# A change to a kernel

A Trainium2 kernel in Tile. Each change is traced through the code before it is run; then its result is given, and at the end why.

## The inputs

The reference program's inputs, by name, type and shape:

~~~text
x: float32 [4, 512, 128]
ctx_1024: float32 [4, 77, 128]
condB_tau: float32 [4]
fside_BxS2_0: float32 [4, 77]
condB_pt: float32 [4]
_lenS2: int32 [4]
L0_xcond_Wq: float32 [128, 128]
L0_xcond_bq: float32 [128]
L0_xcond_Wk: float32 [128, 128]
L0_xcond_bk: float32 [128]
L0_xcond_Wv: float32 [128, 128]
L0_xcond_bv: float32 [128]
L0_xcond_Wo: float32 [128, 128]
L0_xcond_bo: float32 [128]
L0_ffn_ln_gamma: float32 [128]
L0_ffn_ln_beta: float32 [128]
L0_ffn_Wr: float32 [8, 128]
L0_ffn_W12: float32 [8, 1024, 128]
L0_ffn_W3: float32 [8, 128, 512]
L1_xcond_Wq: float32 [128, 128]
L1_xcond_bq: float32 [128]
L1_xcond_Wk: float32 [128, 128]
L1_xcond_bk: float32 [128]
L1_xcond_Wv: float32 [128, 128]
L1_xcond_bv: float32 [128]
L1_xcond_Wo: float32 [128, 128]
L1_xcond_bo: float32 [128]
L1_ffn_w1: float32 [512, 128]
L1_ffn_conv_w: float32 [512, 1, 3]
L1_ffn_conv_b: float32 [512]
L1_ffn_w2: float32 [128, 512]
L2_xcond_W_a: float32 [128, 128]
L2_xcond_W_c: float32 [128, 256]
L2_ffn_Wqkv: float32 [6, 128, 3072]
L2_ffn_q_scale: float32 [6, 64]
L2_ffn_k_scale: float32 [6, 64]
L2_ffn_Wo: float32 [6, 1024, 128]
L2_ffn_ln_g: float32 [6, 128]
L2_ffn_ln_b: float32 [6, 128]
L2_ffn_W1: float32 [6, 128, 682]
L2_ffn_b1: float32 [6, 682]
L2_ffn_W2: float32 [6, 341, 128]
L2_ffn_b2: float32 [6, 128]
L3_xcond_Wq: float32 [128, 128]
L3_xcond_bq: float32 [128]
L3_xcond_Wk: float32 [128, 128]
L3_xcond_bk: float32 [128]
L3_xcond_Wv: float32 [128, 128]
L3_xcond_bv: float32 [128]
L3_xcond_Wo: float32 [128, 128]
L3_xcond_bo: float32 [128]
L3_ffn_Wg: float32 [8, 128]
L3_ffn_W1: float32 [8, 128, 512]
L3_ffn_b1: float32 [8, 512]
L3_ffn_W2: float32 [8, 512, 128]
L3_ffn_b2: float32 [8, 128]
~~~

## The kernel

This version passes the check below. Parts that the changes do not touch are left out, as marked.

~~~python
import math
from contextlib import ExitStack, contextmanager
import numpy as np
import concourse.bass as bass
import concourse.tile as tile
from concourse import mybir
from concourse._compat import with_exitstack
F32 = mybir.dt.float32
BF16 = mybir.dt.bfloat16
I32 = mybir.dt.int32
U32 = mybir.dt.uint32
AF = mybir.ActivationFunctionType
ALU = mybir.AluOpType
AX = mybir.AxisListType
B, S, D, SK = 4, 512, 128, 77
NT = S // 128
NTT = B * NT
H, DK = 16, 8
E, FF = 8, 512
NFC = FF // 128
DEPTH, LH, LD, WIN = 6, 16, 64, 32
INNER = LH * LD
DI = 341
# ... lines 24 to 29 left out
ROW = D + 2
CH_W = [128, 128, DI - 256]
C_ID, C_TRI, C_ONE = 0, 128, 256
# ... lines 33 to 44 left out
R_LG, R_LB, R_B2 = 8, 14, 20
R_E1 = 26
R_B1 = 58
N_ROWS = R_B1 + 36
def constants():
# ... lines 50 to 74 left out
    scale = base.astype(np.float64)[None, :] ** power.astype(np.float64)[:, None]
    scale = np.concatenate([scale, scale], -1)
# ... lines 77 to 103 left out
        self.t, self.taker, self.users, self.left, self.bank = None, None, [], 0, None
    def view(self, *shape, dtype=None):
        t = self.t if dtype is None else self.t.bitcast(dtype)
        v = t[: shape[0], : int(np.prod(shape[1:]))]
        if len(shape) == 3:
            v = v.rearrange("p (a b) -> p a b", b=shape[2])
        elif len(shape) == 4:
            v = v.rearrange("p (a b c) -> p a b c", b=shape[2], c=shape[3])
        return v
class Piece:
    def __init__(self, run, after, takes, uses, cost):
        self.run, self.after, self.takes, self.uses, self.cost = run, after, takes, uses, cost
        self.next, self.path, self.end = [], 0, None
class Plan:
# ... lines 118 to 121 left out
    def bank(self):
        return Slot()
    def buf(self, pool, shape, dtype, name, k=2):
        ring = self.rings.setdefault(name, [])
        ring.append(Slot(lambda: pool.tile(shape, dtype, name=name, bufs=k), ring, k))
        return ring[-1]
    def add(self, run, after=(), takes=(), uses=(), **cost):
        after = [p for p in after if p is not None]
        for s in takes:
            if s.ring is not None:
                i = s.ring.index(s)
                after += [s.ring[i - 1].taker] if i else []
                after += s.ring[i - s.k].users if i >= s.k else []
        for s in uses:
            after.append(s.taker)
        p = Piece(run, list(dict.fromkeys(after)), list(takes), list(uses), cost)
        for s in list(takes) + list(uses):
            s.users.append(p)
            s.left += 1
        for s in takes:
            s.taker = p
        for a in p.after:
            a.next.append(p)
        self.pieces.append(p)
        return p
    def run(self):
        for p in reversed(self.pieces):
            p.path = min(p.cost.values()) + max((n.path for n in p.next), default=0)
        clock = dict.fromkeys(self.engines, 0)
        free = dict.fromkeys(range(8), 0)
        waiting = {p: len(p.after) for p in self.pieces}
        ready = [p for p in self.pieces if not waiting[p]]
        while ready:
            best, reserved = None, 0
            for p in sorted(ready, key=lambda p: -p.path):
                start = max((a.end for a in p.after), default=0)
                n = sum(s.ring is None for s in p.takes)
                if n:
                    if len(free) - reserved < n:
                        reserved = max(reserved, n)
                        continue
                    start = max(start, sorted(free.values())[n - 1])
                    reserved = max(reserved, n)
                e = min(p.cost, key=lambda e: max(start, clock[e]) + p.cost[e])
                start = max(start, clock[e])
                if best is None or start < best[0]:
                    best = start, p, e
            if best is None:
                raise ValueError("no piece can start")
            start, p, e = best
            ready.remove(p)
            for s in p.takes:
                if s.ring is None:
                    s.bank = min(free, key=lambda k: free[k])
                    del free[s.bank]
                    s.t = self.new_bank(s.bank)
                else:
                    s.t = s.make()
            clock[e] = start + p.cost[e]
            p.end = clock[e] + self.LAG[e]
            p.run(self.engines[e])
            for s in p.takes + p.uses:
                s.left -= 1
                if not s.left and s.bank is not None:
                    free[s.bank] = max(q.end for q in s.users)
            for q in p.next:
                waiting[q] -= 1
                if not waiting[q]:
                    ready.append(q)
        if any(p.end is None for p in self.pieces):
            raise ValueError("pieces are left")
@with_exitstack
def tile_kernel(ctx: ExitStack, tc: tile.TileContext, A: dict, out: bass.AP):
    nc = tc.nc
    V, G, SC, PE, DMA = nc.vector, nc.gpsimd, nc.scalar, nc.tensor, nc.sync
    cpool = ctx.enter_context(tc.tile_pool(name="const", bufs=1))
    xpool = ctx.enter_context(tc.tile_pool(name="x", bufs=1))
    small = ctx.enter_context(tc.tile_pool(name="small", bufs=4))
    lnp = ctx.enter_context(tc.tile_pool(name="ln", bufs=2))
# ... lines 201 to 203 left out
    def banks():
        phases[0] += 1
        name = f"ps{phases[0]}"
        with tc.tile_pool(name=name, bufs=1, space=bass.MemoryType.PSUM) as p:
# ... lines 208 to 210 left out
        return homes["one"].tile([128, 512], F32, tag=f"b{k}", bufs=1, name=f"ps_{k}")
# ... lines 212 to 214 left out
        plan = Plan(engines, new_bank)
# ... lines 216 to 229 left out
    def p_tr(*shape):
        return psum(shape, "tr", 2)
# ... lines 232 to 239 left out
    def copy(e, dst, src):
        (e.copy if e is SC else e.tensor_copy)(dst, src)
# ... lines 242 to 245 left out
    ident = cst[:, C_ID : C_ID + 128]
# ... lines 247 to 250 left out
    def three_terms(dst, src, pool, shape, V=V):
# ... lines 252 to 283 left out
    XL = ["L0", "L1", "L3"]
# ... lines 285 to 291 left out
    with banks(), tc.tile_pool(name="prep", bufs=1) as prep:
# ... lines 293 to 321 left out
        t = p_tr(128, 4, D)
        for j in range(4):
            PE.transpose(t[:, j], wraw[:, j], ident)
        evac(wT[:, :4], t)
        t = p_tr(128, 8)
        PE.transpose(t, rows, ident[:8, :8])
        for a, z in ((0, 2), (6, 8)):
            V.tensor_copy(cols[:, a:z], t[:, a:z])
        t = p_tr(128, 2, E)
        for j in range(2):
            PE.transpose(t[:, j], rraw[:, j], ident[:E, :E])
        evac(wr, t)
    def later_weights(plan, pool):
        raw = [plan.buf(pool, [128, 8, D], F32, "raw12") for _ in range(3)]
        rows = plan.buf(pool, [N_ROWS, D], F32, "rows", 1)
        src = [A[f"{n}_xcond_W{m}"] for n in XL[1:] for m in "qkvo"]
        src += [A["L2_xcond_W_a"]] + [A["L2_xcond_W_c"][:, D * k : D * k + D] for k in range(2)]
        for g, r in enumerate(raw):
            bank, n = plan.bank(), min(4, NW - 4 - 4 * g)
            def load(e, g=g, r=r, n=n):
                for j in range(n):
                    e.dma_start(r.t[:, j], src[4 * g + j])
            def flip(e, r=r, n=n, bank=bank):
                for j in range(n):
                    e.transpose(bank.view(128, 4, D)[:, j], r.t[:, j], ident)
            def out(e, g=g, n=n, bank=bank):
                copy(e, wT[:, 4 * g + 4 : 4 * g + 4 + n], bank.view(128, 4, D)[:, :n])
            p = plan.add(load, takes=[r], Q=50 * n)
            p = plan.add(flip, [p], takes=[bank], uses=[r], PE=15 * n)
            plan.add(out, [p], uses=[bank], S=60, V=69)
        bank = plan.bank()
        def blank(e):
            e.memset(rows.t, 0.0)
        def load(e):
            rs = rows.t
            for i in (1, 2):
                vectors(e, rs, i)
            e.dma_start(rs[R_LG : R_LG + DEPTH], A["L2_ffn_ln_g"])
            e.dma_start(rs[R_LB : R_LB + DEPTH], A["L2_ffn_ln_b"])
            e.dma_start(rs[R_B2 : R_B2 + DEPTH], A["L2_ffn_b2"])
            e.dma_start(rs[R_E1 : R_E1 + 32], A["L3_ffn_b1"].rearrange("e (c p) -> (e c) p", p=128))
            for c in range(6):
                off, w = (c // 3) * DI + (c % 3) * 128, CH_W[c % 3]
                e.dma_start(
                    rs[R_B1 + c * DEPTH : R_B1 + (c + 1) * DEPTH, :w], A["L2_ffn_b1"][:, off : off + w]
                )
            e.dma_start(cst[:, C_TRIG:C_TOK], A["cst"][:, C_TRIG:C_TOK])
        def flip(e):
            e.transpose(bank.view(128, N_ROWS), rows.t, ident[:N_ROWS, :N_ROWS])
        def out(e):
            for a, z in ((2, 6), (8, N_ROWS)):
                copy(e, cols[:, a:z], bank.view(128, N_ROWS)[:, a:z])
        p = plan.add(blank, takes=[rows], G=30)
        p = plan.add(load, [p], uses=[rows], Q=500)
        p = plan.add(flip, [p], takes=[bank], uses=[rows], PE=20)
        plan.add(out, [p], uses=[bank], S=45, V=40)
    def col(r):
        return cols[:, r : r + 1]
    tables = ctx.enter_context(tc.tile_pool(name="tables", bufs=1, space=bass.MemoryType.DRAM))
    sent, back = [], []
    for i, cap in enumerate((CAP0, CAP3, CAP3)):
        n = -(-E * cap // 128)
        sent.append(tables.tile([128 * n, ROW], F32, name=f"sent{i}"))
    for i in range(2):
        back.append(tables.tile([2 * NTT * 128, D], F32, name=f"back{i}"))
    def clear(pool, i):
        t = pool.tile([128, NT, D], F32, name="xn")
# ... lines 389 to 400 left out
    def moments(src):
        st = small.tile([128, NT, 6], F32, name="ln_st")
        mv = small.tile([128, NT, 2], F32, name="ln_mv")
        for t in range(NT):
            V.bn_stats(st[:, t], src[:, t])
        for t in range(NT):
            V.bn_aggr(mv[:, t], st[:, t])
        rs = small.tile([128, NT], F32, name="ln_rs")
        G.tensor_scalar(rs, mv[:, :, 1], 1e-5, None, ALU.add)
        G.tensor_tensor(rs, rs, mhalf[:, :NT], ALU.pow)
        return mv, rs
    def layernorm(dst, src, found=None):
        mv, rs = found or moments(src)
        for t in range(NT):
# ... lines 415 to 427 stand in the diff
            if twice:
                e.tensor_scalar(rs.t, mv.t[:, :, 1], 1.0 + 1e-5, 1e-10, ALU.mult, ALU.add)
            else:
# ... lines 431 to 446 stand in the diff
        def transposes(e):
            s = src()
            for t in range(NT):
                e.transpose(bank.view(*shape, dtype=dtype)[:, t], s[:, t], ident if idt is None else idt)
        def out(e):
            (evacuate or copy)(e, dst.t, bank.view(*shape, dtype=dtype))
        p = plan.add(transposes, after, takes=[bank], PE=cost)
        if evacuate:
            return plan.add(out, [p], takes=[dst], uses=[bank], S=79), p
        return plan.add(out, [p], takes=[dst], uses=[bank], S=59, V=69), p
    def to_features(src):
        t = p_tr(128, NT, 128)
        for i in range(NT):
            PE.transpose(t[:, i], src[:, i], ident)
# ... lines 461 to 467 left out
    def open_cross(es):
        pool = es.enter_context(tc.tile_pool(name="cross", bufs=1))
        cross["vpad"] = pool.tile([SK, B, H // 4, 4, 32], F32, name="vpad")
        cross["onep"] = pool.tile([SK, 16, 32], F32, name="onep")
        cross["km"] = pool.tile([128, B, 4, SK], F32, name="km")
        cross["maxes"] = [pool.tile([128, NT, 4, 32], F32, name=f"maxes{j}") for j in range(2)]
        cross["blank"] = False
# ... lines 475 to 488 left out
    def context(plan, pool, i, after=()):
# ... lines 490 to 494 left out
        def keys(e):
            e.matmul(kb.view(128, B, SK), wk, ctxT, start=True, stop=True)
        def biased(e):
            for b in range(B):
                e.tensor_scalar(
                    kT.t[:, b], kb.view(128, B, SK)[:, b], col(R_BK[i]), tau[:, b : b + 1],
                    ALU.add, ALU.mult,
                )
        def values(e):
            r = slice(32 * i, 32 * i + 1)
# ... lines 505 to 508 left out
        p = plan.add(keys, after, takes=[kb], PE=60)
        k = plan.add(biased, [p], takes=[kT], uses=[kb], V=100)
        done = []
        for g in range(4):
            def masked(e, g=g):
                e.tensor_scalar(km[:, :, g], kT.t, cst[:, C_HM + g : C_HM + g + 1], None, ALU.mult)
            done.append(plan.add(masked, [k], uses=[kT], V=48, G=104))
        p = plan.add(values, after, takes=[vb], PE=180)
        for g in range(4):
            def spread(e, g=g):
                t = vb.view(SK, B, D).rearrange("p b (j g d) -> p b j g d", g=4, d=DK)
                copy(e, vpad[:, :, :, g, DK * g : DK * g + DK], t[:, :, :, g])
            done.append(plan.add(spread, [p] + blank[:1], uses=[vb], V=29, S=34))
        return done + blank[1:]
    def cross_attention(plan, wp, i, keys, start):
        wq, wo = wT[:, 4 * i], wT[:, 4 * i + 3]
        vpad, onep, km, maxes = (cross[n] for n in ("vpad", "onep", "km", "maxes"))
        quads = [slice(32 * j, 32 * j + 32) for j in range(4)]
        turned, last = [], []
        for b in range(B):
            xn = plan.buf(wp, [128, NT, D], F32, "xa_n")
            p = norm(plan, b, start[b], xn, "xa")
            xnT = plan.buf(wp, [128, NT, 128], F32, "xa_t")
            p, q = features(plan, lambda xn=xn: xn.t, [p], xnT)
            xn.users.append(q)
            bank, qT = plan.bank(), plan.buf(wp, [128, S], F32, "qT", 3)
            def queries(e, bank=bank, xnT=xnT):
                e.matmul(bank.view(128, S), wq, xnT.t.rearrange("p a b -> p (a b)"), start=True, stop=True)
            def biased(e, bank=bank, qT=qT):
                SC.activation(qT.t, bank.view(128, S), AF.Identity, bias=col(R_BQ[i]))
            p = plan.add(queries, [p], takes=[bank], uses=[xnT], PE=88)
            p = plan.add(biased, [p], takes=[qT], uses=[bank], S=69)
            found = []
            for tt in range(NT):
# ... lines 543 to 555 left out
                for j in range(4):
# ... lines 557 to 560 left out
                    after = [p, turned[b - 2]] if b > 1 else [p]
                    found.append(plan.add(largest, after, uses=[got[j]], V=43))
            def twice(e, b=b):
# ... lines 564 to 586 left out
            for g in range(4):
# ... lines 588 to 595 left out
                es = []
# ... lines 597 to 637 left out
            def out(e, shares=shares, bank=bank):
                copy(e, shares.t, bank.view(128, S))
# ... lines 640 to 668 left out
        at = rp.tile([128, NT], F32, name="t2at")
        V.tensor_reduce(at, c, AX.X, ALU.max)
        return c, at
    class Routing:
# ... lines 673 to 682 left out
            self.before = rp.tile([128, nk, E], F32, name="before", bufs=1)
# ... lines 684 to 694 left out
        def row(self, plan, b, after):
# ... lines 696 to 703 left out
            def scaled(e, dst, src):
                e.activation(dst, src, AF.Identity, scale=col(R_GAM), bias=col(R_BET))
            p, _ = features(
                plan, lambda: rows[:, :, 0, :D], [p], xT, evacuate=None if self.apart else scaled
            )
            gates, pr, m = plan.bank(), buf(full, "p"), buf([128, NT], "pm")
# ... lines 710 to 784 left out
            for k in range(2):
                for tt in range(NT):
# ... lines 787 to 791 left out
                    after = [p, doubled, self.sent] + self.cleared
# ... lines 793 to 798 left out
            def out(e):
                e.tensor_copy(self.all1, bank.view(128, E))
# ... lines 801 to 817 left out
    def experts(plan, wp, tables, results, cap, after, turn_in, hidden, down, arrived, all1=None):
# ... lines 819 to 847 left out
        for e0 in range(E):
# ... lines 849 to 868 left out
            for i in range(0, ni, 4):
                bank, part = plan.bank(), size[i : i + 4]
                n = sum(part)
                def flip(e, i=i, part=part, bank=bank, xe=xe):
                    for j, m in enumerate(part):
                        e.transpose(
                            bank.t[:, 128 * j : 128 * j + m], xe.t[:m, i + j, :D], ident[:m, :m]
                        )
                def out(e, i=i, n=n, bank=bank, xT=xT):
                    (turn_in or copy)(e, xT.t[:, 128 * i : 128 * i + n], bank.t[:, :n])
# ... lines 879 to 886 left out
            done = []
# ... lines 888 to 891 left out
            for i, m in enumerate(size):
                bank = plan.bank()
                def product(e, e0=e0, i=i, m=m, bank=bank, hT=hT):
                    down(e, e0, bank.view(128, D)[:m], hT.t[:, :, 128 * i : 128 * i + m])
# ... lines 896 to 921 left out
    def bit_weights(plan, mp, wp):
        w1, w2 = (wp.tile([128, NFC, 128], F32, name=f"bw{k}", bufs=1) for k in range(2))
# ... lines 924 to 930 left out
        row = plan.buf(wp, [128, FF], F32, "cbrow", 1)
# ... lines 932 to 939 left out
        loaded = plan.add(load, takes=[row], Q=200)
        done = [plan.add(magics, G=30, V=20)]
# ... lines 942 to 967 left out
        for j in range(3):
# ... lines 969 to 972 left out
            def flip(e, bank=bank, wj=wj):
                for c in range(NFC):
                    e.transpose(bank.view(128, NFC, 128)[:, c], wj.t[:, c], ident)
            def out(e, j=j, bank=bank):
                copy(e, w1T[:, j], bank.view(128, FF))
# ... lines 978 to 980 left out
        bank = plan.bank()
# ... lines 982 to 987 left out
        done.append(plan.add(out2, [p], uses=[bank], S=59, V=69))
        return done, w1T, w2T, cb, out_scale, magic
    def bit_ffn(plan, wp, weights, start):
        done, w1T, w2T, cb, out_scale, magic = weights
        last = []
        for b in range(B):
            xn = plan.buf(wp, [128, NT, D], F32, "bx_n")
# ... lines 995 to 1019 left out
            def flip(e, xn=xn, bank=bank):
                for t in range(NT):
                    e.transpose(bank.view(128, NT, 128)[:, t], xn.t[:, t], ident)
            def out(e, xqT=xqT, bank=bank):
                copy(e, xqT.t[:, 1 : S + 1], bank.view(128, S))
# ... lines 1025 to 1028 left out
            for tt in range(NT):
# ... lines 1030 to 1072 left out
                def flip(e, hq=hq, tb=tb):
                    for c in range(NFC):
                        e.transpose(tb.view(128, NFC, 128, dtype=BF16)[:, c], hq.t[:, c], identb)
                def turned(e, hqT=hqT, tb=tb):
                    copy(e, hqT.t, tb.view(128, NFC, 128, dtype=BF16))
                def down(e, hqT=hqT, ob=ob):
                    for c in range(NFC):
                        e.matmul(
                            ob.view(128, D), hqT.t[:, c], w2T[:, c],
                            start=(c == 0), stop=(c == NFC - 1),
                        )
# ... lines 1084 to 1093 left out
    def window_tables(plan, kp, wp):
        pt = kp.tile([128, B], F32, name="pt")
        leni = kp.tile([128, B], I32, name="leni")
        end, st, pe = (kp.tile([128, B], F32, name=n) for n in ("end", "st", "pe"))
# ... lines 1098 to 1102 left out
        bank = plan.bank()
# ... lines 1104 to 1121 left out
        def keys(e):
# ... lines 1123 to 1129 left out
        done = [plan.add(bell, [p], S=46)]
        q = plan.add(keys, takes=[bank], PE=60)
        done.append(plan.add(kept, [p, q], uses=[bank], V=48))
        return done, wk, neg, gauss
    def window_attention(plan, wp, tables, start):
        done, wk, neg, gauss = tables
        full = [128, NT, SK]
        last = []
        for b in range(B):
            xn, xnT = (plan.buf(wp, [128, NT, D], F32, n) for n in ("wa_n", "wa_t"))
# ... lines 1140 to 1184 left out
            def out(e, cb=cb, cT=cT):
                copy(e, cT.t, cb.view(128, NT, 128))
            def final(e, fb=fb, cT=cT, xnT=xnT):
                t = fb.view(128, NT, D)
                for tt in range(NT):
                    e.matmul(t[:, tt], cT.t[:, tt], wT[:, 13], start=True, stop=False)
                    e.matmul(t[:, tt], xnT.t[:, tt], wT[:, 14], start=False, stop=True)
# ... lines 1192 to 1197 left out
            p = plan.add(final, [p], takes=[fb], uses=[cT, xnT], PE=185)
            p = plan.add(tanh, [p], takes=[y], uses=[fb], S=60)
            last.append(plan.add(residual, [p], uses=[y], V=69, G=130))
        return last
    def first_part(kept):
        with ExitStack() as es:
            pool = lambda name, bufs=2: es.enter_context(tc.tile_pool(name=name, bufs=bufs))
# ... lines 1205 to 1208 left out
            with tc.tile_pool(name="xw0", bufs=2) as wp, planned() as plan:
                keys = context(plan, wp, 0)
                done = cross_attention(plan, wp, 0, keys, [[]] * B)
                fill, send, send_back = clear(lnp, 0)
# ... lines 1213 to 1216 left out
                for b in range(B):
                    R.row(plan, b, [done[b]])
                for e0 in range(E):
                    raw, raw3 = (plan.buf(wp, [128, 8, D], F32, "raw12"), plan.buf(wp, [128, FF], F32, "raw3"))
                    def load(e, e0=e0, raw=raw, raw3=raw3):
                        e.dma_start(raw.t, A["L0_ffn_W12"][e0].rearrange("(c p) d -> p c d", p=128))
                        e.dma_start(raw3.t, A["L0_ffn_W3"][e0])
                    loaded = plan.add(load, keys, takes=[raw, raw3], Q=350)
                    for g in range(3):
                        bank = plan.bank()
                        def flip(e, g=g, raw=raw, raw3=raw3, bank=bank):
                            for j in range(4):
                                src = raw.t[:, 4 * g + j] if g < 2 else raw3.t[:, 128 * j : 128 * j + 128]
                                e.transpose(bank.view(128, 4, 128)[:, j], src, ident)
                        def out(e, e0=e0, g=g, bank=bank):
                            dst = w12[:, e0, 4 * g : 4 * g + 4] if g < 2 else w3[:, e0]
                            copy(e, dst, bank.view(128, 4, 128))
                        p = plan.add(flip, [loaded], takes=[bank], uses=[raw if g < 2 else raw3], PE=58)
                        plan.add(out, [p], uses=[bank], S=60, V=69)
            kp = kept()
            with tc.tile_pool(name="m0w", bufs=2) as wp, planned() as plan:
                def turn_in(e, dst, t):
                    e.activation(dst, t, AF.Identity, scale=col(R_GAM), bias=col(R_BET))
                def hidden(plan, e0, c, hT, xT, at, after, first_):
# ... lines 1241 to 1246 left out
                    def times(e):
                        e.tensor_tensor(hT.t[:, c, at], u.view(128, n), hT.t[:, c, at], ALU.mult)
                    p = plan.add(
                        products, after, takes=[g, u] + ([hT] if first_ else []),
# ... lines 1251 to 1253 left out
                    return plan.add(times, [p], uses=[u, hT], V=48)
                def down(e, e0, t, h):
                    for c in range(NFC):
                        e.matmul(t, h[:, c], w3[:, e0, c], start=(c == 0), stop=(c == NFC - 1))
                sends, issued = experts(
                    plan, wp, sent[:1], back[0], CAP0, [], turn_in, hidden, down, R.issued
                )
                weights = bit_weights(plan, kp, wp)
                tables_ = window_tables(plan, kp, wp)
                context(plan, wp, 1, sends[-5].after)
            return issued, weights, tables_
    def middle_part(issued, weights, tables_, Y):
        with ExitStack() as es:
            yp = es.enter_context(tc.tile_pool(name="y0", bufs=2))
            wp = es.enter_context(tc.tile_pool(name="xw1", bufs=2))
            with planned() as plan:
                start = collect(plan, yp, back[0], issued, [])
                last = cross_attention(plan, wp, 1, [], start)
                last = bit_ffn(plan, wp, ([],) + weights[1:], [[p] for p in last])
                last = window_attention(plan, wp, ([],) + tables_[1:], last)
                for b in range(B):
                    xn, bank = plan.buf(wp, [128, NT, D], F32, "y_n", 1), plan.bank()
                    p = norm(plan, b, [last[b]], xn, "yn")
                    def flip(e, xn=xn, bank=bank):
                        for t in range(NT):
                            e.transpose(bank.view(128, NT, 128)[:, t], xn.t[:, t], ident)
                    def low(e, b=b, bank=bank):
                        copy(e, Y[b][0:64, 0:S], bank.view(128, S)[0:64])
                    def high(e, b=b, bank=bank):
                        copy(e, Y[b][64:128, 1 : S + 1], bank.view(128, S)[64:128])
# ... lines 1284 to 1290 stand in the diff
            w1 = yp.tile([128, E, FF], F32, name="w1")
            w2 = yp.tile([128, E, NFC, D], F32, name="w2")
            b2 = yp.tile([128, E, D], BF16, name="b2")
# ... lines 1294 to 1300 stand in the diff
                    row = plan.buf(wp, [128, D], F32, "b2f")
                    def load(e, e0=e0, row=row):
                        e.dma_start(w1[:, e0], A["L3_ffn_W1"][e0])
                        e.dma_start(w2[:, e0], A["L3_ffn_W2"][e0].rearrange("(c p) d -> p c d", p=128))
                        e.dma_start(row.t, A["L3_ffn_b2"][e0].partition_broadcast(128))
                    def terms(e, e0=e0, row=row):
                        three_terms(b2[:, e0], row.t, wp, [128, D], e)
                    p = plan.add(load, keys, takes=[row], Q=250)
                    plan.add(terms, [p], uses=[row], V=120)
                all1 = R.totals(plan)
            with tc.tile_pool(name="m3w", bufs=2) as wp, planned() as plan:
                def hidden(plan, e0, c, hT, xT, at, after, first_):
                    g, n = plan.bank(), at.stop - at.start
                    def product(e):
                        e.matmul(
                            g.view(128, n), w1[:, e0, 128 * c : 128 * c + 128], xT.t[:, at],
                            start=True, stop=True,
                        )
                    def gelu(e):
                        e.activation(
                            hT.t[:, c, at], g.view(128, n), AF.Gelu, bias=col(R_E1 + NFC * e0 + c)
                        )
                    p = plan.add(
                        product, after, takes=[g] + ([hT] if first_ else []),
                        uses=[xT] + ([] if first_ else [hT]), PE=49,
                    )
                    return plan.add(gelu, [p], uses=[g, hT], S=49)
                def down(e, e0, t, h):
                    m = h.shape[-1]
                    e.matmul(t, first[0:32, :m], b2[0:32, e0], start=True, stop=False)
                    for c in range(NFC):
                        e.matmul(t, h[:, c], w2[:, e0, c], start=False, stop=(c == NFC - 1))
                sends, issued = experts(
                    plan, wp, sent[1:], back[1], CAP3, [], None, hidden, down, R.issued,
                    (R.all1, None),
                )
                last = collect(plan, wp, back[1], issued, sends)
                for b in range(B):
# ... lines 1339 to 1345 stand in the diff
            wp = es.enter_context(tc.tile_pool(name="lw", bufs=2))
            qp = es.enter_context(tc.tile_pool(name="lq", bufs=2))
            tp = es.enter_context(tc.tile_pool(name="lt", bufs=2))
            vp = es.enter_context(tc.tile_pool(name="lv", bufs=3))
            swapped = {}
            def pair(tag):
                t = homes["pair"].tile([128, 2, 512], F32, tag=tag, bufs=1, name=f"ps_{tag}")
                return t
            def add_y(b, t, bias=None):
                for r, o in ((slice(0, 64), 0), (slice(64, 128), 1)):
                    dst = Y[b][r, o : o + S]
                    if bias is None:
                        V.tensor_tensor(dst, t[r], dst, ALU.add)
                    else:
                        V.scalar_tensor_tensor(dst, t[r], bias[r], dst, ALU.add, ALU.add)
            class Tile:
                def __init__(self, i, b, tt):
                    self.i, self.b, self.tt = i, b, tt
                    self.rot, self.raw, self.ss = {}, {}, None
            def load(i):
                W = A["L2_ffn_Wqkv"][i]
                w = []
                for j in range(4):
                    t = wp.tile([128, 512], F32, name="wqk", bufs=8)
                    DMA.dma_start(t, W[:, 512 * j : 512 * j + 512])
                    w.append(t)
                wv = wp.tile([128, 2, 512], F32, name="wv")
                for x0 in range(2):
                    DMA.dma_start(
                        wv[:, x0].rearrange("p (k d) -> p k d", d=LD),
                        W[:, 2 * INNER :].rearrange("p (k x d) -> p x k d", x=2, d=LD)[:, x0],
# ... lines 1377 to 1385 stand in the diff
                DMA.dma_start(w2[: CH_W[2], 2], A["L2_ffn_W2"][i][256:DI])
                qs = wp.tile([128, 2, LD], F32, name="qs")
                DMA.dma_start(qs[:, 0], A["L2_ffn_q_scale"][i].partition_broadcast(128))
                DMA.dma_start(qs[:, 1], A["L2_ffn_k_scale"][i].partition_broadcast(128))
                return w, wv, wo, w1, w2, qs
            def tables(qs):
                tabs = wp.tile([128, 4, NT, LD], F32, name="tabs")
                for j in range(4):
                    o = C_TRIG + j * NT * LD
                    src = cst[:, o : o + NT * LD].rearrange("p (t d) -> p t d", d=LD)
                    if j % 2 == 0:
                        G.tensor_tensor(
                            tabs[:, j], src, bc(qs[:, j // 2], [128, NT, LD], 1), ALU.mult
                        )
                    else:
                        for x0 in range(2):
                            a, z = slice(32 * x0, 32 * x0 + 32), slice(32 - 32 * x0, 64 - 32 * x0)
                            G.tensor_tensor(
                                tabs[:, j, :, a], src[:, :, a],
# ... lines 1405 to 1407 left out
            def queries_or_keys(T, kind, c):
# ... lines 1409 to 1411 left out
                lhs = Y[b][:, 128 * tt : 128 * tt + 128]
                t = p_mm(128, 8, LD)
                PE.matmul(t, lhs, T.w[2 * kind + c], start=True, stop=True)
                sq = tp.tile([128, 8, LD], F32, name="sq")
                SC.activation(sq, t, AF.Square)
                T.raw[kind, c] = t, sq
            def rotate(T, kind, c):
                tt = T.tt
                t, sq = T.raw.pop((kind, c))
                a = tp.tile([128, 8, LD], F32, name="rc", bufs=6)
                V.tensor_tensor(a, t, bc(T.tabs[:, 2 * kind, tt], [128, 8, LD], 1), ALU.mult)
                r = tp.tile([128, 8, LD], F32, name="rs")
# ... lines 1424 to 1435 left out
            def normalise(T):
# ... lines 1437 to 1441 left out
                SC.activation(y, ss, AF.Ln, scale=-2.0)
                SC.activation(y, y, AF.Exp, scale=-0.5)
# ... lines 1444 to 1450 left out
            def turned(T, kind):
# ... lines 1452 to 1457 left out
                for c in range(2):
                    SC.copy(
# ... lines 1460 to 1466 left out
            def values(T, x0):
# ... lines 1468 to 1475 left out
                t = p_tr(128, 8, LD)
                src = Y[b] if x0 == 0 else swapped[b]
                PE.matmul(t, src[:, 128 * tt : 128 * tt + 128], T.wv[:, x0], start=True, stop=True)
# ... lines 1479 to 1489 left out
            def scores(T):
                T.banks = pair("sc").rearrange("p z (k d) -> p z k d", d=64)
                for w in range(4):
                    for z in range(2):
                        r = slice(64 * (z ^ (w // 2)), 64 * (z ^ (w // 2)) + 64)
# ... lines 1495 to 1499 left out
                for k in range(LH // 2):
                    for w in range(4):
                        for z in range(2):
                            r = slice(64 * (z ^ (w // 2)), 64 * (z ^ (w // 2)) + 64)
# ... lines 1504 to 1508 left out
            def softmax(T):
                P = tp.tile([128, LH // 2, 2, LD], F32, name="P", bufs=1)
# ... lines 1511 to 1517 left out
                SC.activation(T.P, T.P, AF.Exp, scale=8.0)
            def probabilities(T):
                T.PT = tp.tile([128, LH // 2, 128], F32, name="PT", bufs=1)
                for g in range(2):
                    SC.copy(T.PT[:, 4 * g : 4 * g + 4], to_features(T.P[:, 4 * g : 4 * g + 4]))
            def average(T, g):
                if g == 0:
                    T.attn = tp.tile([128, LH // 2, 2, LD], F32, name="attn", bufs=1)
                T.means = pair("av")[:, :, : 4 * LD + 4].rearrange("p x (k d) -> p x k d", d=LD + 1)
                for k in range(4):
                    for w in range(4):
                        for x0 in range(2):
                            r = slice(64 * (x0 ^ (w // 2)), 64 * (x0 ^ (w // 2)) + 64)
# ... lines 1531 to 1543 left out
            def attended(T):
                flat = T.attn.rearrange("p k x d -> p k (x d)")
                T.aT = tp.tile([128, LH // 2, 128], F32, name="aT", bufs=1)
                for g in range(2):
                    SC.copy(T.aT[:, 4 * g : 4 * g + 4], to_features(flat[:, 4 * g : 4 * g + 4]))
# ... lines 1549 to 1553 left out
            def residual(T):
                t = T.out
                for r, o in ((slice(0, 64), 0), (slice(64, 128), 1)):
                    dst = Y[T.b][r, 128 * T.tt + o : 128 * T.tt + o + 128]
                    V.tensor_tensor(dst, t[r], dst, ALU.add)
            def ff_moments(F):
                F.t = pair("sc")[:, 0].rearrange("p (a b) -> p a b", b=128)
                for tt in range(NT):
                    PE.transpose(F.t[:, tt], Y[F.b][:, 128 * tt : 128 * tt + 128], ident)
                F.xn = lnp.tile([128, NT, D], F32, name="xn")
                SC.copy(F.xn, F.t)
                F.found = moments(F.xn)
            def ff_norm(F):
                layernorm(F.xn, F.xn, F.found)
            def ff_turn(F):
                t = pair("sc")[:, 0]
                for tt in range(NT):
                    PE.transpose(t[:, 128 * tt : 128 * tt + 128], F.xn[:, tt], ident)
                F.xnT = lnp.tile([128, S], F32, name="xnT")
# ... lines 1573 to 1579 stand in the diff
                    n, o = CH_W[c], DI + 128 * c
                    PE.matmul(t[:n, j], F.w1[:, o : o + n], F.xnT, start=True, stop=True)
                for j, c in enumerate(chunks):
                    n = CH_W[c]
                    SC.activation(
                        F.h[:n, c], t[:n, j], AF.Gelu, bias=col(R_B1 + (3 + c) * DEPTH + F.i)[:n]
                    )
            def ff_up(F, *chunks):
                t = pair("sc")
                for j, c in enumerate(chunks):
                    n, o = CH_W[c], 128 * c
                    PE.matmul(t[:n, j], F.w1[:, o : o + n], F.xnT, start=True, stop=True)
                for j, c in enumerate(chunks):
                    n = CH_W[c]
                    V.scalar_tensor_tensor(
                        F.h[:n, c], t[:n, j], col(R_B1 + c * DEPTH + F.i)[:n], F.h[:n, c],
                        ALU.add, ALU.mult,
                    )
            def ff_down(F):
                t = pair("sc")[:, 0]
                for c in range(3):
                    n = CH_W[c]
                    PE.matmul(t, F.w2[:n, c], F.h[:n, c], start=(c == 0), stop=(c == 2))
                add_y(F.b, t, col(R_B2 + F.i))
            def swap(b):
                t = tp.tile([128, S], F32, name="yw")
                SC.copy(
                    t.rearrange("p (t x d) -> p t x d", t=NT, x=2)[:, :, ::-1],
                    Y[b][:, 0:S].rearrange("p (t x d) -> p t x d", t=NT, x=2),
                )
                swapped[b] = t
            def ff_stage(F, phase, second):
                F.w1, F.w2 = loaded[F.i][3:5]
                if phase == 0 and not second:
                    ff_moments(F)
                elif phase == 1:
                    ff_gate(F, 0, 1) if second else ff_turn(F)
                elif phase == 2 and second:
                    ff_up(F, 0, 1)
                elif phase == 2:
                    ff_gate(F, 2)
                    SC.preload_act_table_set(EXP_LN)
                elif phase == 3:
                    ff_down(F) if second else ff_up(F, 2)
            tiles = [Tile(i, b, tt) for i in range(DEPTH) for b in range(B) for tt in range(NT)]
            rows = [Tile(i, b, 0) for i in range(DEPTH) for b in range(B)]
            loaded = {0: load(0)}
# ... lines 1627 to 1633 stand in the diff
                m, phase = divmod(n - 6, 4)
                F = rows[m] if 0 <= m < len(rows) else None
                if T:
                    if n % 16 == 7 and T.i + 1 < DEPTH:
                        loaded[T.i + 1] = load(T.i + 1)
                    if n == 4:
                        fill, send, send_back = clear(lnp, 1)
                        fill(G)
                        send(DMA)
                        send_back(DMA)
                    if n % 16 == 15 and T.i + 1 < DEPTH:
                        tabs[T.i + 1] = tables(loaded[T.i + 1][5])
                    T.before = tiles[n - 1] if T.tt else None
                    T.w, T.wv, T.wo = loaded[T.i][:3]
# ... lines 1648 to 1654 left out
                if F:
                    ff_stage(F, phase, False)
# ... lines 1657 to 1678 left out
                if T and T.tt == NT - 1 and n + 1 < len(tiles):
                    swap(tiles[n + 1].b)
                if T1:
                    scores(T1)
                if T:
                    rotate(T, 1, 1)
                if T:
                    normalise(T)
                if T1:
                    softmax(T1)
                if T2:
                    project_out(T2)
                    residual(T2)
                if F and phase == 0:
                    ff_norm(F)
                if T:
                    values(T, 0)
# ... lines 1696 to 1710 stand in the diff
            G.memset(y[64:128, 0:1], 0.0)
            Y.append(y)
        with ExitStack() as es:
# ... lines 1714 to 1723 stand in the diff
    nc = bacc.Bacc("TRN2", target_bir_lowering=False, num_devices=1)
    arrays, A = {}, {}
    for name, a in {**inputs, "cst": constants()}.items():
        a = np.ascontiguousarray(a)
        key = f"in_{name.strip('_')}_dram"
        arrays[key] = a
        A[name] = nc.dram_tensor(key, a.shape, mybir.dt.from_np(a.dtype), kind="ExternalInput").ap()
    out = nc.dram_tensor("out_0_dram", (B, S, D), F32, kind="ExternalOutput").ap()
    with tile.TileContext(nc) as tc:
        tile_kernel(tc, A, out)
    r = run_bass_kernel_spmd(nc, [arrays], core_ids=[0])
    return r.results[0]["out_0_dram"]
~~~

## The check

Each version is built for the chip and then run in the instruction-level simulator with its race detector on. The run must end, and the outputs must be finite and agree with the reference within bounds. A version can fail by a data race, a semaphore race, a deadlock, NaN or inf, wrong values, a read of memory that it has not written, or a refusal by the build. The simulator fills memory that was never written with NaN and refuses most reads of bytes that still belong to an earlier tile. Tile gives a tile its slot at its first write; tiles of one tag take their slots in the order in which the code first writes them, while other ready work may be reordered; a deadlock over slots is found when the kernel is built. The race detector takes semaphore waits and drains, with what follows from them, as order. Queue order serves between TensorE's matmuls and transposes, except in the row-tile case below; on another engine it does not order a compute instruction's write after an earlier compute instruction's read, whatever the distance. It also counts as data races, when nothing orders them, two engines on one PSUM bank and 32-partition quadrant, reads included; two matmuls from different row tiles of one tiling mode into one bank and quadrant; and two Pool instructions in which different Q7 cores both read or both write the same 16 partitions, the cores being counted from each operand's start partition. A wait on an engine's compute instruction covers its earlier compute instructions. Most reads of SBUF or PSUM bytes last written under another tensor's name are refused, padding included.

## Change 1, to the kernel above

~~~diff
--- before.py
+++ after.py
@@ -415,13 +415,14 @@
             V.tensor_scalar(
                 dst[:, t], src[:, t], mv[:, t, 0:1], rs[:, t : t + 1], ALU.subtract, ALU.mult
             )
-    def norm(plan, b, after, dst, name, twice=False):
+    def norm(plan, b, after, dst, name, twice=False, src=None):
         st = plan.buf(small, [128, NT, 6], F32, f"{name}_st")
         mv = plan.buf(small, [128, NT, 2], F32, f"{name}_mv")
         rs = plan.buf(small, [128, NT], F32, f"{name}_rs")
         def find(e):
+            v = src.t if src else x[b]
             for t in range(NT):
-                e.bn_stats(st.t[:, t], x[b][:, t])
+                e.bn_stats(st.t[:, t], v[:, t])
             for t in range(NT):
                 e.bn_aggr(mv.t[:, t], st.t[:, t])
         def inverse(e):
@@ -431,16 +432,17 @@
                 e.tensor_scalar(rs.t, mv.t[:, :, 1], 1e-5, None, ALU.add)
             e.tensor_tensor(rs.t, rs.t, mhalf[:, :NT], ALU.pow)
         def apply(e):
-            d = dst.t if isinstance(dst, Slot) else dst
+            d, v = dst.t if isinstance(dst, Slot) else dst, src.t if src else x[b]
             for t in range(NT):
                 e.tensor_scalar(
-                    d[:, t], x[b][:, t], mv.t[:, t, 0:1], rs.t[:, t : t + 1],
+                    d[:, t], v[:, t], mv.t[:, t, 0:1], rs.t[:, t : t + 1],
                     ALU.subtract, ALU.mult,
                 )
-        p = plan.add(find, after, takes=[st, mv], V=124)
+        seen = [src] if src else []
+        p = plan.add(find, after, takes=[st, mv], uses=seen, V=124)
         p = plan.add(inverse, [p], takes=[rs], uses=[mv], G=135)
         takes = [dst] if isinstance(dst, Slot) else []
-        return plan.add(apply, [p], takes=takes, uses=[mv, rs], V=112, G=175)
+        return plan.add(apply, [p], takes=takes, uses=[mv, rs] + seen, V=112, G=175)
     def features(plan, src, after, dst, cost=54, idt=None, dtype=None, rows=128, evacuate=None, width=128):
         bank = plan.bank()
         shape = [rows, NT, width]
@@ -1284,7 +1286,7 @@
                     p = plan.add(flip, [p], takes=[bank], uses=[xn], PE=54)
                     plan.add(low, [p], uses=[bank], S=59, V=69)
                     plan.add(high, [p], uses=[bank], S=59, V=69)
-    def last_part():
+    def last_part(lf, Y, weights):
         with ExitStack() as es:
             pool = lambda name, bufs=2: es.enter_context(tc.tile_pool(name=name, bufs=bufs))
             yp, mp = pool("y3", 1), pool("m3")
@@ -1294,7 +1296,10 @@
             R = Routing(mp, wr[:, 1], CAP3, True)
             with tc.tile_pool(name="xw3", bufs=2) as wp, planned() as plan:
                 keys = context(plan, wp, 2)
-                done = cross_attention(plan, wp, 2, keys, [[]] * B)
+                start = [[add_local(plan, Y, b, [])] for b in range(B - 1)]
+                p = last_feed_forward(plan, lf, Y, weights)
+                start.append([add_local(plan, Y, B - 1, [p])])
+                done = cross_attention(plan, wp, 2, keys, start)
                 for b in range(B):
                     R.row(plan, b, [done[b]])
                 for e0 in range(E):
@@ -1339,7 +1344,7 @@
                     def store(e, b=b):
                         e.dma_start(out[b].rearrange("(t p) d -> p t d", p=128), x[b])
                     plan.add(store, last[b], Q=40)
-    def local_transformer(Y):
+    def local_transformer(Y, lf):
         with ExitStack() as es:
             es.enter_context(banks())
             es.enter_context(tc.manual_schedule())
@@ -1377,9 +1382,9 @@
                     )
                 wo = wp.tile([128, 8, D], F32, name="wo")
                 DMA.dma_start(wo, A["L2_ffn_Wo"][i].rearrange("(c p) d -> p c d", p=128))
-                w1 = wp.tile([128, 2 * DI], F32, name="lw1")
+                w1 = lf.tile([128, 2 * DI], F32, name="lw1")
                 DMA.dma_start(w1, A["L2_ffn_W1"][i])
-                w2 = wp.tile([128, 3, D], F32, name="lw2")
+                w2 = lf.tile([128, 3, D], F32, name="lw2")
                 DMA.dma_start(
                     w2[:, 0:2], A["L2_ffn_W2"][i][0:256].rearrange("(c p) d -> p c d", p=128)
                 )
@@ -1573,7 +1578,7 @@
                 SC.activation(
                     F.xnT, t, AF.Identity, scale=col(R_LG + F.i), bias=col(R_LB + F.i)
                 )
-                F.h = tp.tile([128, 3, S], F32, name="fh", bufs=1)
+                F.h = lf.tile([128, 3, S], F32, name="fh", bufs=1)
             def ff_gate(F, *chunks):
                 t = pair("sc")
                 for j, c in enumerate(chunks):
@@ -1627,7 +1632,7 @@
             tabs = {0: tables(loaded[0][5])}
             swap(0)
             SC.preload_act_table_set(EXP_LN)
-            for n in range(len(tiles) + 10):
+            for n in range(len(tiles) + 2):
                 T = tiles[n] if n < len(tiles) else None
                 T1 = tiles[n - 1] if 0 <= n - 1 < len(tiles) else None
                 T2 = tiles[n - 2] if 0 <= n - 2 < len(tiles) else None
@@ -1696,15 +1701,83 @@
                     values(T, 1)
                 if F:
                     ff_stage(F, phase, True)
-            for b in range(B):
-                for r, o in ((slice(0, 64), 0), (slice(64, 128), 1)):
-                    t = p_tr(128, NT, 64)
-                    for tt in range(NT):
-                        PE.transpose(
-                            t[:, tt], Y[b][r, 128 * tt + o : 128 * tt + o + 128], ident[r, r]
-                        )
-                    V.tensor_tensor(x[b][:, :, r], x[b][:, :, r], t, ALU.add)
-    with tc.tile_pool(name="y", bufs=1) as yp:
+            return loaded[DEPTH - 1][3:5]
+    def last_feed_forward(plan, lf, Y, weights):
+        w1, w2 = weights
+        i, b, chunks = DEPTH - 1, B - 1, range(3)
+        bank, raw = plan.bank(), plan.buf(lnp, [128, NT, D], F32, "xn")
+        def flip(e):
+            for t in range(NT):
+                e.transpose(bank.view(128, NT, 128)[:, t], Y[b][:, 128 * t : 128 * t + 128], ident)
+        def out(e):
+            copy(e, raw.t, bank.view(128, NT, 128))
+        p = plan.add(flip, takes=[bank], PE=54)
+        p = plan.add(out, [p], takes=[raw], uses=[bank], S=59, V=69)
+        xn = plan.buf(lnp, [128, NT, D], F32, "xn")
+        p = norm(plan, b, [p], xn, "yn", src=raw)
+        xnT = plan.buf(lnp, [128, NT, 128], F32, "xnT")
+        def scaled(e, dst, src):
+            e.activation(dst, src, AF.Identity, scale=col(R_LG + i), bias=col(R_LB + i))
+        p, q = features(plan, lambda: xn.t, [p], xnT, evacuate=scaled)
+        xn.users.append(q)
+        h = plan.buf(lf, [128, 3, S], F32, "fh", 1)
+        gates, ups, sum_ = ([plan.bank() for _ in c] for c in (chunks, chunks, [0]))
+        def product(o, banks_):
+            def run(e):
+                for c in chunks:
+                    n, a = CH_W[c], o + 128 * c
+                    e.matmul(
+                        banks_[c].view(n, S), w1[:, a : a + n], xnT.t.rearrange("p a b -> p (a b)"),
+                        start=True, stop=True,
+                    )
+            return run
+        def gelu(e):
+            for c in chunks:
+                n = CH_W[c]
+                e.activation(
+                    h.t[:n, c], gates[c].view(n, S), AF.Gelu,
+                    bias=col(R_B1 + (3 + c) * DEPTH + i)[:n],
+                )
+        def times(e):
+            for c in chunks:
+                n = CH_W[c]
+                e.scalar_tensor_tensor(
+                    h.t[:n, c], ups[c].view(n, S), col(R_B1 + c * DEPTH + i)[:n], h.t[:n, c],
+                    ALU.add, ALU.mult,
+                )
+        def down(e):
+            for c in chunks:
+                n = CH_W[c]
+                e.matmul(
+                    sum_[0].view(128, S), w2[:n, c], h.t[:n, c], start=(c == 0), stop=(c == 2)
+                )
+        def add(e):
+            for r, o in ((slice(0, 64), 0), (slice(64, 128), 1)):
+                dst = Y[b][r, o : o + S]
+                e.scalar_tensor_tensor(
+                    dst, sum_[0].view(128, S)[r], col(R_B2 + i)[r], dst, ALU.add, ALU.add
+                )
+        g = plan.add(product(DI, gates), [p], takes=gates, uses=[xnT], PE=284)
+        u = plan.add(product(0, ups), [p], takes=ups, uses=[xnT], PE=284)
+        p = plan.add(gelu, [g], takes=[h], uses=gates, S=330)
+        p = plan.add(times, [p, u], uses=ups + [h], V=215)
+        p = plan.add(down, [p], takes=sum_, uses=[h], PE=284)
+        return plan.add(add, [p], uses=sum_, V=152)
+    def add_local(plan, Y, b, after):
+        halves = [plan.bank(), plan.bank()]
+        def flip(e):
+            for r, o in ((slice(0, 64), 0), (slice(64, 128), 1)):
+                for tt in range(NT):
+                    a = 128 * tt + o
+                    e.transpose(halves[o].view(128, NT, 64)[:, tt], Y[b][r, a : a + 128], ident[r, r])
+        def add(e):
+            for o in range(2):
+                v = x[b][:, :, 64 * o : 64 * o + 64]
+                e.tensor_tensor(v, v, halves[o].view(128, NT, 64), ALU.add)
+        p = plan.add(flip, after, takes=halves, PE=60)
+        return plan.add(add, [p], uses=halves, V=84)
+    with ExitStack() as stay:
+        yp = stay.enter_context(tc.tile_pool(name="y", bufs=1))
         Y = []
         for b in range(B):
             y = yp.tile([128, S + 1], F32, name=f"y{b}", tag=f"y{b}")
@@ -1714,10 +1787,11 @@
             open_cross(es)
             kept = lambda: es.enter_context(tc.tile_pool(name="b1", bufs=1, side="right"))
             middle_part(*first_part(kept), Y)
-        local_transformer(Y)
-    with ExitStack() as es:
-        open_cross(es)
-        last_part()
+        lf = stay.enter_context(tc.tile_pool(name="lf", bufs=2, side="right"))
+        weights = local_transformer(Y, lf)
+        with ExitStack() as es:
+            open_cross(es)
+            last_part(lf, Y, weights)
 def kernel(**inputs):
     import concourse.bacc as bacc
     from concourse.bass_utils import run_bass_kernel_spmd
~~~

### Trace

1. The hunks, in order.
- `norm` gains `src`; `find` and `apply` read `src.t` in place of `x[b]` and list it in `uses`.
- `last_part` takes `lf, Y, weights`; its first plan gains `add_local` for b = 0..3 and `last_feed_forward`, which feed `start`.
- `local_transformer` takes `lf`; tags `lw1` [128, 682], `lw2` [128, 3, 128] and `fh` [128, 3, 512] move to pool `lf`.
- The loop shrinks from `len(tiles) + 10` to `len(tiles) + 2` trips.
- The closing transposes into `x` go; `loaded[5][3:5]` is returned.
- New `last_feed_forward`: rings `xn` (twice), `xnT`, `yn_*`, `fh`, and nine PSUM banks.
- New `add_local`: two banks per batch.
- Pools `y` and `lf` (`bufs=2`, right side) now live through `last_part`.

2. Which feed-forward stages does the shorter loop drop? `len(tiles)` = 6·4·4 = 96 and `len(rows)` = 24. With `m, phase = divmod(n - 6, 4)`, row 0 runs at n = 6..9, row 11 at n = 50..53 and row 22 at n = 94..97. Row 23 (i = 5, b = 3) ran at n = 98..101. The new range ends at n = 97, so row 22 gets phase 3 with `ff_down`, and row 23 is dropped whole. `T2 = tiles[n - 2]` reaches tile 95 at n = 97, so the last `residual(T2)` still runs. Trips 102..105 had no T, T1, T2 or F. The old constant 10 exceeds the 6 that row 23 needs; the surplus trips are empty in the printed lines. Lines 1648 to 1678 are left out. Exactly one row is owed, and `i, b = DEPTH - 1, B - 1` is that row.

3. Does `last_feed_forward` compute the same stage?
- It transposes `Y[b][:, 128 * t : 128 * t + 128]` as `ff_moments` does.
- `norm` with `twice=False` adds 1e-5 and raises to `mhalf`, as `moments` does.
- The gate columns start at `DI + 128 * c`: 341, 469, 597, and 597 + 85 = 682 is the width of `w1`.
- The bias rows are `R_B1 + (3 + c) * DEPTH + 5` = 81, 87, 93, below `N_ROWS` = 94. The up rows are 63, 69, 75.
- `down` sets `start=(c == 0)` on one bank and reads `h.t[:n, c]` only on the rows that `gelu` wrote.
- `add` matches `add_y` with offsets 0 and 1.

Each output is [n, 512] fp32, one bank. `times` and `add` have one PSUM input each and run on V only; their SBUF operands start on the same partition (0, or 64 for the upper half). The arithmetic agrees line for line.

4. Are the weights still those of layer 5? `load(5)` is issued at n = 71 (`n % 16 == 7`, T.i = 4). With `bufs=2` it takes the slot of layer 3, whose last row (m = 15) ends at n = 69. No later `load` follows, since `T.i + 1 < DEPTH` fails for i = 5. `lf` stays open in `stay`, so `w1` and `w2` are read under their own names. `fh` has `bufs=1` in both places; the new tile follows the one of row 22, last read by `ff_down` at n = 97.

5. Do the `lnp` tags have enough slots? `plan.buf` passes `name="xn", bufs=2`, the same tag as `F.xn` and `clear`. `raw` and `xn` are live together in `apply`, which needs both slots. The earlier holders are `F.xn` of rows 21 and 22, whose reads are all traced in the local loop. `clear(lnp, 1)` at n = 4 is followed at once by `fill`, `send` and `send_back`. Ring order: `apply` takes index 1 after the taker of index 0, `out`. `xnT` is [128, 4, 128] against [128, 512], the same 2048 bytes. A ring `yn_st` is new in this plan, and its tag carries `bufs=2` as in `middle_part`. Whether the left-out lines 1294 to 1296 hold an `xn` tile cannot be read. From the printed lines no slot cycle forms.

6. Can the plan stall over eight banks? A stall would raise "no piece can start".
- `g` takes 3, `u` takes 3, `down` 1, each `add_local` flip 2.
- Gates are freed by `gelu`, which needs only `h`. Ups are freed by `times`, which needs no bank. `down` then takes one bank with gates already free.
- `halves` are freed by `add`, which takes nothing.
- In `run`, a skipped piece sets `reserved = max(reserved, n)`, at most 3 for the new pieces, and pieces with n = 0 are never skipped.

A stall needs holders whose release depends on more banks. The body of `cross_attention` (lines 543 to 637) is left out, so its holding pattern is not read. The new pieces give their banks back without asking for another, but for the ups: `times` also waits for `gelu`, and so for the three banks of `g`.

7. Is the trace order right for `Y` and `x`? Tile derives its dependencies from the order in which pieces run. For b = 3 the chain is `flip`, …, `add`, then `add_local(plan, Y, B - 1, [p])`, so the transposes read the finished `Y[3]`. `cross_attention` calls `norm(plan, b, start[b], ...)`, and `start[b]` holds the `add` into `x[b]`. Every later use of `x[b]` in the printed lines descends from it. `Y[0..2]` are final when the loop ends. The columns read are 128·3 + 1 + 128 = 513 = S + 1 at most, inside the tile.

8. Does `add_local` collide in PSUM? `ident[r, r]` for r = 0:64 and r = 64:128 puts the transposes on different row tiles. The Trainium skill, "PSUM — Partial Sum Buffer", states that different row tiles may not write one bank at the same time. Here `halves[o]` gives each row tile its own bank, both taken by one piece and so distinct. Before and after on TensorE stand full 128-row instructions of another tiling mode, or another `flip` that reuses a freed bank. That reuse is a new tile under tag `b{k}` with `bufs=1`, which waits for the release after the V `add`. Each view is 4·64·4 = 1024 bytes. In `last_feed_forward` every bank has a single reader engine after its writer. `view` is called inside the run functions, after `s.t` is set.

9. Which waits went with the removed block and the moved pool exit? The removed transposes and adds only ordered `Y` into `x`, which step 7 restores. The `local_transformer` pools still close on return, before `open_cross`.

10. Does SBUF hold the longer-lived pools? Per partition, `y` is 4 × 2052 bytes, padded, about 8.1 KiB. `lf` is 2 × 2728 + 2 × 1536 + 6144 = 14672 bytes before padding, about 14.4 KiB with it. In the local phase the tags merely move, so the total is unchanged. In `last_part` about 22.5 KiB are added to `w1` 16 KiB, `w2` 16 KiB, `b2` 2 KiB and `cross` (8192 + 2048 + 4928 + 4096 bytes, about 19 KiB). The Trainium skill, "SBUF — State Buffer", gives about 208 KiB usable. The pools `m3`, `xw3`, `m3w` and the constants are left out, so the total cannot be formed. For scale, `first_part` holds `y`, `cross`, `w12` and `w3` (8·8·128 and 8·4·128 elements per partition, 48 KiB if fp32) with similar work pools. That is near the 34 + 14.4 KiB of the new `last_part`, though the `CAP3` buffers are unknown.

11. Weighing. No printed line gives a certain fault. The possible ones are an SBUF overflow at build (step 10) and a bank stall in the plan (step 6); both rest on lines left out. The riskiest new access is the pair of row-tile transposes in `add_local`, closed by `halves = [plan.bank(), plan.bank()]`. Next is the read of `Y[3]`, closed by `add_local(plan, Y, B - 1, [p])`. The version is expected to pass.

Verdict before the run: it passes the check (chance of passing: 70 in 100).

### Result

The version passed the check. It also gave the right result on a Trainium2 chip.

## Why change 1 passed

A near version failed with a data race:

~~~text
PsumBankConflict: PSUM bank conflict (core 0): PE WRITE(ps_0_34195) and the earlier PE WRITE(ps_0_34195) both use PSUM bank 0, partitions 0-31, and nothing orders them: the earlier instruction is PE instruction #21279 and engine PE is only synchronized with PE instructions through #21275. PSUM collision: two Tensor Engine matmuls from different row tiles (stationary operands at SBUF partitions 0 and 64, tiling mode 64x128) write the same PSUM bank quadrant (partitions 0-127 and 0-127) without ordering. The PE array runs different row tiles of one tiling mode concurrently; on trn2 this is NRT error 1004 (PSUM_COLLISION) at 4 or more fp32 columns per matmul and silently wrong sums at 1-2 colum [cut]
~~~

From that version to this one:

~~~diff
--- before.py
+++ after.py
@@ -1765,16 +1765,16 @@
         return plan.add(add, [p], uses=sum_, V=152)
     def add_local(plan, Y, b, after):
-        bank = plan.bank()
+        halves = [plan.bank(), plan.bank()]
         def flip(e):
-            t = bank.view(128, 2, NT, 64)
             for r, o in ((slice(0, 64), 0), (slice(64, 128), 1)):
                 for tt in range(NT):
                     a = 128 * tt + o
-                    e.transpose(t[:, o, tt], Y[b][r, a : a + 128], ident[r, r])
+                    e.transpose(halves[o].view(128, NT, 64)[:, tt], Y[b][r, a : a + 128], ident[r, r])
         def add(e):
-            v = x[b].rearrange("p t (r d) -> p r t d", r=2)
-            e.tensor_tensor(v, v, bank.view(128, 2, NT, 64), ALU.add)
-        p = plan.add(flip, after, takes=[bank], PE=60)
-        return plan.add(add, [p], uses=[bank], V=80)
+            for o in range(2):
+                v = x[b][:, :, 64 * o : 64 * o + 64]
+                e.tensor_tensor(v, v, halves[o].view(128, NT, 64), ALU.add)
+        p = plan.add(flip, after, takes=halves, PE=60)
+        return plan.add(add, [p], uses=halves, V=84)
     with ExitStack() as stay:
         yp = stay.enter_context(tc.tile_pool(name="y", bufs=1))
~~~

The easiest place to break was `flip` in `add_local`. Its transposes read `Y[b][r, a : a + 128]` from partitions 0:64 and then 64:128, two row tiles of one tiling mode, and both outputs cover PSUM partitions 0-127. The Trainium skill, "PSUM — Partial Sum Buffer", states that different row tiles may not write one bank at the same time and that software must keep them apart; the check gives queue order no weight between different row tiles of one tiling mode in one bank and quadrant.

The near version took a single `bank = plan.bank()` and wrote both halves into `bank.view(128, 2, NT, 64)`, 2·4·64·4 = 2048 bytes, one bank. Its message names two PE writes to one tile, `ps_0_34195`, in bank 0, with stationary operands at partitions 0 and 64 in mode 64x128: #21279 against an engine synchronized only through #21275. Only `add_local` differs between the two versions, and there one `flip` writes a single tile from both row tiles, o = 0 and then o = 1. Disjoint columns do not help, since the rule goes by bank and quadrant.

`halves = [plan.bank(), plan.bank()]` closes this: one piece takes both, `run` does `del free[s.bank]` after each pick, so `halves[o]` are distinct banks. The removed block was safe because `t = p_tr(128, NT, 64)` stood inside the loop over `r`, a fresh tile per half. The near version on a chip: not run.

The trace in hindsight. The forecast was right. Step 8 decided it: it named the row-tile transposes, the rule and the two banks, which are the lines the near version lacked. Some remarks were false, none deciding. Step 5 calls lines 1294 to 1296 left out, but they stand in the diff (`R = Routing(...)`, the `xw3` pool, `keys = context(plan, wp, 2)`) and name no `xn` tile. Step 2 calls lines 1648 to 1678 left out, though `if F:` and `ff_stage(F, phase, False)` among them are printed. Step 8 calls the TensorE neighbours of `flip` full 128-row instructions, but `cross_attention` also has matmuls on `first[0:32]`, and most matmuls of `context` and `cross_attention` are not printed. The counts hold: 96 tiles, row 22 at n = 94..97, nine banks, bias rows 81, 87, 93, `lf` at 14672 bytes before padding. Steps 2, 6 and 10 rested on left-out lines, and step 10's 48 KiB guessed fp32 for `w12` and `w3`. The result settles the open doubts: SBUF holds `y` and `lf` through `last_part`, the plan does not stall over eight banks, no `xn` slot cycle forms, and the shorter loop drops only row 23.

To carry over. When transposes or matmuls of one tiling mode whose operands start at partitions 0 and 64 are moved into one piece and write the same PSUM partitions, check that each row tile writes a PSUM bank of its own or that a wait or an explicit drain stands between them. Disjoint columns of one bank and TensorE queue order do not separate them.
